# A change to a kernel

A Trainium2 kernel in raw Bass. Each change is traced through the code before it is run; then its result is given, and at the end why.

## The inputs

From the reference program:

~~~python
kernel_name = 'mk_adaln_attn_ffn_d1_seqx_r4_9fc849'
~~~

The reference program's inputs, by name, type and shape:

~~~text
x: float32 [8, 512, 256]
itok_B_0_7: int32 [8]
L0_cond_weight: float32 [8, 256, 256]
L0_cond_bias: float32 [8, 256]
L0_attn_W_Q: float32 [256, 256]
L0_attn_W_K: float32 [256, 256]
L0_attn_W_V: float32 [256, 256]
L0_attn_W_o: float32 [256, 256]
L0_cond2_wi: float32 [1024, 256]
L0_cond2_wo: float32 [256, 1024]
L0_cond2_common_wi_a: float32 [16, 256]
L0_cond2_common_wi_b: float32 [1024, 16]
L0_cond2_common_wo_a: float32 [16, 1024]
L0_cond2_common_wo_b: float32 [256, 16]
L0_cond2_experts_wi_a: float32 [8, 16, 256]
L0_cond2_experts_wi_b: float32 [8, 1024, 16]
L0_cond2_experts_wo_a: float32 [8, 16, 1024]
L0_cond2_experts_wo_b: float32 [8, 256, 16]
L0_ffn_w1: float32 [8, 256, 512]
L0_ffn_b1: float32 [8, 512]
L0_ffn_w2: float32 [8, 512, 512]
L0_ffn_b2: float32 [8, 512]
L0_ffn_w3: float32 [8, 512, 256]
L0_ffn_b3: float32 [8, 256]
L0_ffn_gate_w: float32 [256, 8]
L0_ffn_gate_b: float32 [8]
~~~

## The kernel

This version passes the check below. Parts that the changes do not touch are left out, as marked.

~~~python
from contextlib import ExitStack
import concourse.bass as bass
from concourse import mybir
F32 = mybir.dt.float32
F32R = mybir.dt.float32r
BF16 = mybir.dt.bfloat16
I32 = mybir.dt.int32
U32 = mybir.dt.uint32
ALU = mybir.AluOpType
ACT = mybir.ActivationFunctionType
AX = mybir.AxisListType
P = 128
B, S, D = 8, 512, 256
KD = D // P
TB = S // P
# ... lines 16 to 19 left out
F = 1024
KF = F // P
R = 16
RANK = 2 * R
COPIES = 4
LORA_LOADS, LORA_HIGHS, LORA_LOWS = 4, 6, 4
BASE_PIECES = 8
NE = 8
H = 512
KH = H // P
NT = B * TB
ROW = D + NE
AHEAD = 4
TILES = (2 * B * S + NE * (P - 1)) // P
assert TILES % 2
TW = TILES + TILES % 2
# ... lines 36 to 43 stand in the diff
W_PIECE = 512
W_PIECES = W_ALL // W_PIECE
W_SLOTS = 3
PV_BANK = 6
PAIRS = HEADS // 2
# ... lines 49 to 58 left out
def chunk_at(n):
    return divmod(n, CHUNKS) if 0 <= n < PAIRS * CHUNKS else None
# ... lines 61 to 71 left out
FILLERS = ([(("hid", j), k) for j in range(HID_EARLY, KF) for k in range(KD)] +
           [(("x1", t2), 0) for t2 in range(TB // 2)] + [(("low_o", 0), piece) for piece in range(LOW_PIECES)] +
           [(("h", t), piece) for t in range(TB) for piece in range(H_PIECES)] +
           [(("next", 0), 0), (("next", 0), 1), (("ht", 0), 0), (("next", 1), 0), (("ht", 1), 0), (("next", 1), 1),
            (("gate", 0), 0), (("softmax", 0), 0)])
FILL_COUNTS = [2] * 5 + [1] * 7 + [0] + [1] * 5 + [0, 1, 0, 1, 1, 1, 0] + [2] * 5 + [0, 1, 0, 1]
# ... lines 78 to 86 stand in the diff
            if (leads if name[0] == "next" else feeds)]
def opening(attends, feeds):
    quads = [[(w, 4 * c + pair) for pair in range(4)] for c in range(KD) for w in ("qs", "ks")]
    order = [] if feeds else [("cond", o) for o in range(KD)]
    order += [("q", 0), ("k", 0), ("x1t", 0), ("x1t", 1), ("q", 1), ("k", 1), ("v", 0)]
    order += quads[0] + [("low_i", 0)] + quads[1] + [("hid", 0), ("v", 1)] + quads[2] + [("hid", 1)] + quads[3]
    order += [("hid", j) for j in range(2, HID_EARLY)]
    ours = ("cond", "q", "k", "v", "qs", "ks")
    return [n for n in order if (attends if n[0] in ours else feeds)]
def psum_plan(attends, feeds, leads, routes):
    rings = {"linear": [4, 5, PV_BANK, 0, 1, 2, 3, 7], "score": [0, 1, 2], "filler": [3, 7], "st": [4, 5],
             "pv": [PV_BANK]}
    if not attends:
# ... lines 100 to 108 left out
    for name in opening(attends, feeds):
        take(name, "linear")
    for step in range(STEPS):
        score, late, m, quad, norm, scale = work_at(step) if attends else (None,) * 6
# ... lines 113 to 117 left out
            take(("m", m), "score")
        if norm is not None:
            take(("nn", norm), "score")
        if scale is not None:
            take(("nr", scale), "score")
# ... lines 123 to 129 stand in the diff
    if not attends:
        take(("pre", 1), "filler")
    return plan, uses
assert len(FILL_COUNTS) == STEPS and len(FILLERS) == sum(FILL_COUNTS)
class Round:
    kinds = [(n < B, n > 0, n < B - 1, n > 1) for n in range(B + 1)]
    plans = [psum_plan(*kind) for kind in kinds]
    def __init__(self, n):
        attends, feeds, self.leads, routes = Round.kinds[n]
        self.n = n
        self.b = n if attends else None
        self.p = n - 1 if feeds else None
        self.routed = n - 2 if routes else None
        self.plan = Round.plans[n][0]
        self.opening = opening(attends, feeds)
# ... lines 145 to 151 left out
def build_kernel(nc, xT, x_cond_w, x_cond_b, itok, wq, wk, wv, wo, wi_t, wo_t, lora_at, lora_wb, lora_ao, lora_bo,
                 gate_w, gate_b, w_all, b1, b2, b3, ident, maskd, tri, sel, marks, route_c,
                 tile_c, pads, out):
    hrows = nc.dram_tensor("hrows", [B * S, ROW], F32, kind="Internal").ap()
    id_table = nc.dram_tensor("id_table", [NE * CAP, 1], F32, kind="Internal").ap()
# ... lines 157 to 159 left out
    part_a = ExitStack()
    with outer:
        def sb(name, shape, dt, ctx=outer):
            return ctx.enter_context(nc.sbuf_tensor(name, shape, dt))
        def sem(name):
            return outer.enter_context(nc.semaphore(name))
# ... lines 166 to 169 left out
        itok_sb = sb("itok_sb", [1, B], I32)
# ... lines 171 to 180 left out
        with ExitStack() as weights:
            wst = sb("wst", [P, W_SLOTS, 2, W_ALL], F32R, weights)
# ... lines 183 to 187 left out
        x1t = sb("x1t", [P, KD, S], F32, part_a)
        wc_sb = sb("wc_sb", [P, KD, D], F32, part_a)
        bc_sb = sb("bc_sb", [P, KD], F32, part_a)
        with ExitStack() as shared:
            wq_raw = sb("wq_raw", [P, KD, D], F32, shared)
        wq_low = sb("wq_low", [P, KD, D], F32R, part_a)
        wq_high = sb("wq_high", [P, KD, D], F32R, part_a)
        with ExitStack() as shared:
            wk_raw = sb("wk_raw", [P, KD, D], F32, shared)
        wk_low = sb("wk_low", [P, KD, D], F32R, part_a)
        wk_high = sb("wk_high", [P, KD, D], F32R, part_a)
        with ExitStack() as shared:
            wv_raw = sb("wv_raw", [P, KD, D], F32, shared)
        wv_low = sb("wv_low", [P, KD, D], F32R, part_a)
        wv_high = sb("wv_high", [P, KD, D], F32R, part_a)
        wo_sb = sb("wo_sb", [P, KD, D], F32, part_a)
# ... lines 204 to 220 left out
        wf_high = sb("wf_high", [P, KF, D], F32R, part_a)
        with ExitStack() as shared:
            wf_raw = sb("wf_raw", [P, KF, D], F32, shared)
        wf_low = sb("wf_low", [P, KF, D], F32R, part_a)
# ... lines 225 to 229 left out
        ao_cat = sb("ao_cat", [P, KF, COPIES, RANK], F32R, part_a)
        with ExitStack() as shared:
            bo_raw = sb("bo_raw", [COPIES * RANK, D], F32, shared)
        bo = sb("bo", [COPIES * RANK, D], F32R, part_a)
        with ExitStack() as shared:
            low_i = sb("low_i", [COPIES * RANK, S], F32R, shared)
        low_o = sb("low_o", [COPIES * RANK, S], F32R, part_a)
        with ExitStack() as shared:
            parts = sb("parts", [P, KD, 4, S], F32R, shared)
        hid_high = sb("hid_high", [P, KF, S], F32R, part_a)
# ... lines 240 to 243 left out
        hid_low = sb("hid_low", [P, KF, S], F32R, part_a)
# ... lines 245 to 247 left out
        with ExitStack() as shared:
            bo_top = sb("bo_top", [COPIES * RANK, D], F32R, shared)
            ao_raw = sb("ao_raw", [P, KF, RANK], F32, shared)
        x1_sb = sb("x1_sb", [P, TB, D], F32, part_a)
# ... lines 252 to 260 left out
        ones_b = sb("ones_b", [P, P], BF16, part_a)
        top = sb("top", [P, TB], F32, part_a)
        lg2 = sb("lg2", [P, TB, NE], F32, part_a)
        rk = sb("rk", [P, 2, TB, NE], F32, part_a)
        hot = sb("hot", [P, 2, TB, NE], F32, part_a)
# ... lines 266 to 280 stand in the diff
        run_end = sb("run_end", [1, NE], I32)
        ids = sb("ids", [P, TILES], U32)
        ids_t = sb("ids_t", [P, P], F32)
        count = sb("count", [P, NE], F32)
        count_i = sb("count_i", [P, 2, NE], I32)
# ... lines 286 to 291 left out
        block_f = sb("block_f", [P, 1], F32)
        block_id = sb("block_id", [P, 1], U32)
        starts = sb("starts", [1, TILES, NE - 1], F32)
        expert_f = sb("expert_f", [1, TILES], F32)
        turns = sb("turns", [1, 2, TILES], F32)
# ... lines 297 to 316 stand in the diff
        s_const = sem("s_const")
        s_sel_f = sem("s_sel_f")
        s_sel = sem("s_sel")
        s_mid = sem("s_mid")
        s_x_high = sem("s_x_high")
# ... lines 322 to 348 left out
        s_wpiece = sem("s_wpiece")
        s_whigh = sem("s_whigh")
        s_wlow = sem("s_wlow")
        s_wsplit = sem("s_wsplit")
        s_ends = sem("s_ends")
        s_pads = sem("s_pads")
        s_tile_c = sem("s_tile_c")
        s_hots = sem("s_hots")
        s_put = sem("s_put")
        s_id_put = sem("s_id_put")
        s_block = sem("s_block")
        s_ids_t = sem("s_ids_t")
        s_slots = sem("s_slots")
        s_w = sem("s_w")
        s_bias = sem("s_bias")
        s_gid = sem("s_gid")
        s_xg = sem("s_xg")
        s_wsel = sem("s_wsel")
# ... lines 367 to 380 left out
        def filled(eng, name, rd):
            i, k = rd.plan[name]
            eng.wait_ge(full[i], rd.start(i, k + 1))
# ... lines 384 to 386 left out
        def vacant(eng, name, rd, after=()):
# ... lines 388 to 425 left out
        def _(sp):
# ... lines 427 to 429 left out
            def expert_of(b):
                return sp.value_load(itok_sb[0:1, bass.ds(b, 1)], min_val=0, max_val=NE - 1)
            def load_in(b, e):
                sp.dma_start(x_in[:, :, :], xT[bass.ds(b, 1), :, :, :].rearrange("o p k t -> (o p) k t")
                             ).then_inc(s_in, 16)
                sp.dma_start(wc_sb[:, :, :], x_cond_w[bass.ds(e, 1), :, :, :].rearrange("o p k t -> (o p) k t")
                             ).then_inc(s_in, 16)
                sp.dma_start(bc_sb[:, :], x_cond_b[bass.ds(e, 1), :, :].rearrange("o p k -> (o p) k")
                             ).then_inc(s_in, 16)
            def load_lora(e):
                sp.dma_start(at_raw[:, :, :], lora_at[bass.ds(e, 1), :, :, :].rearrange("o p k r -> (o p) k r")
                             ).then_inc(s_lora, 16)
                sp.dma_start(wb_raw[:, :], lora_wb[bass.ds(e, 1), :, :].rearrange("o r n -> (o r) n")
                             ).then_inc(s_lora, 16)
                sp.dma_start(ao_raw[:, :, :], lora_ao[bass.ds(e, 1), :, :, :].rearrange("o p k r -> (o p) k r")
                             ).then_inc(s_lora, 16)
                sp.dma_start(bo_raw[:, :], lora_bo[bass.ds(e, 1), :, :].rearrange("o r n -> (o r) n")
                             ).then_inc(s_lora, 16)
            def load_res(b):
                sp.dma_start(x1t[:, :, :], xT[bass.ds(b, 1), :, :, :].rearrange("o p k t -> (o p) k t")
# ... lines 450 to 454 left out
            def wait_for(rd, sems, names, values):
                for name, v in zip(names, values):
                    sp.wait_ge(sems[rd.plan[name][0]], v)
                    sp.sem_inc(s_tick, 1)
# ... lines 459 to 468 stand in the diff
                    sp.wait_ge(s_w, 16 * r)
                sp.dma_start(wst[:, (1 - r) % W_SLOTS, :, :].bitcast(F32),
                             wsplit[r:r + 1, :, :, :].rearrange("o p h n -> (o p) h n")).then_inc(s_w, 16)
            def turn(rd, last=False):
                if rd.b is None:
                    filled(sp, ("ks", HEADS // 2 - 1), Round(rd.p))
# ... lines 475 to 480 stand in the diff
                        e_next = expert_of(b1_)
                        if rd.p is None:
                            v_read = value(rd, conds[-1], 1)
                            v_cond = [value(rd, n, 2) for n in conds]
# ... lines 485 to 488 left out
                if rd.p is not None:
# ... lines 490 to 492 left out
                    v_x1 = [value(rd, n, 2) for n in x1s]
# ... lines 494 to 504 left out
                if rd.p is not None:
                    wait_for(rd, free, x1s, v_x1)
                    if rd.b is not None:
                        load_res(rd.b)
# ... lines 509 to 520 stand in the diff
                        load_lora(e)
                    sp.wait_ge(s_hdone, v_hdone)
                    sp.sem_inc(s_tick, 1)
                    sp.dma_start(hrows[bass.ds(p * S, S), :].rearrange("(t p) d -> p t d", p=P),
                                 h_sb[:, :, :]).then_inc(s_hout, 16)
# ... lines 526 to 540 left out
            sp.dma_start(gb_sb[:, :], gate_b.partition_broadcast(P)).then_inc(s_mid, 16)
            sp.dma_start(route_sb[:, :], route_c).then_inc(s_mid, 16)
            sp.dma_start(id_table.rearrange("(n p) o -> n (p o)", p=P), pads).then_inc(s_pads, 16)
            turn(Round(0))
            for b in range(1, B - 1):
                turn(Round(b))
            turn(Round(B - 1), last=True)
# ... lines 548 to 553 stand in the diff
                v_out = sp.snap(v_end + before_c[BL3])
                sp.wait_ge(full[BL3], v_out)
                sp.sem_inc(s_tick, 1)
                load_run(r)
            sp.wait_ge(s_w, 16 * NE)
            sp.wait_ge(s_add, 16 * TILES)
        @block.tensor
        def _(pe):
# ... lines 562 to 565 left out
            def product(rd, n, piece=None):
# ... lines 567 to 582 left out
                elif what in ("q", "k"):
# ... lines 584 to 589 left out
                    w_high, w_low = (wq_high, wq_low) if what == "q" else (wk_high, wk_low)
                    for k in range(KD):
                        for w, x in ((w_high, cond_high), (w_high, cond_low), (w_low, cond_high)):
                            ins = mm(dst()[:, :], w[:, k, m * P:(m + 1) * P], x[:, k, :],
                                     start=(k == 0 and w is w_high and x is cond_high), stop=(k == KD - 1 and w is w_low))
                elif what == "v":
# ... lines 596 to 598 left out
                    for u in range(2):
                        t = 2 * m + u
                        for k in range(KD):
                            for x, w in ((cond_high, wv_high), (cond_high, wv_low), (cond_low, wv_high)):
                                ins = mm(dst()[:, u * D:(u + 1) * D], x[:, k, t * P:(t + 1) * P], w[:, k, :],
                                         start=(k == 0 and x is cond_high and w is wv_high),
                                         stop=(k == KD - 1 and x is cond_low))
                elif what in ("qs", "ks"):
                    c, pair = divmod(m, 4)
                    if pair:
                        return
                    slot = 0 if what == "qs" else 2
# ... lines 611 to 613 left out
                    for u in range(2):
                        for pair in range(4):
                            rows = slice(PART * pair, PART * (pair + 1))
                            ins = mm(at(quad[pair], rd)[:, :], sel_sb[rows, slot + u, :], parts[rows, c, slot + u, :],
# ... lines 618 to 629 left out
                elif what == "low_o":
                    if piece == 0:
                        vacant(pe, n, rd, [("hid", j) for j in range(KF)])
                        pe.wait_ge(s_lora_low, p * LORA_LOWS + 3)
                    per = KF // LOW_PIECES
                    for j in range(per * piece, per * (piece + 1)):
                        for g in (hid_high, hid_low):
                            ins = mm(dst()[:, :], ao_cat[:, j, :, :].rearrange("p c r -> p (c r)"), g[:, j, :],
                                     start=(j == 0 and g is hid_high), stop=(j == KF - 1 and g is hid_low))
                    if piece < LOW_PIECES - 1:
                        return
                elif what == "x1t":
# ... lines 642 to 647 left out
                elif what == "hid":
# ... lines 649 to 660 left out
                elif what == "h":
                    if piece == 0:
                        vacant(pe, n, rd, [("hid", j) for j in range(KF)] if m == 0 else ())
                    per = KF // H_PIECES
                    for j in range(per * piece, per * (piece + 1)):
                        rows = slice(m * P, (m + 1) * P)
                        for g, w in ((hid_high, wf_high), (hid_high, wf_low), (hid_low, wf_high)):
                            mm(dst()[:, 0:D], g[:, j, rows], w[:, j, :],
# ... lines 669 to 671 left out
                    if m == 0:
                        drained(pe, ("low_o", 0), rd)
                        pe.wait_ge(s_lora_low, p * LORA_LOWS + LORA_LOWS)
                    ins = mm(dst()[:, 0:D], low_o[:, m * P:(m + 1) * P], bo[:, :], start=False, stop=True)
# ... lines 676 to 696 left out
                else:
                    vacant(pe, n, rd)
                    for u in range(2):
                        t = 2 * m + u
                        for k in range(KD):
                            ins = nc.tensor.transpose(dst()[:, u * D + k * P:u * D + (k + 1) * P],
                                                      x1t[:, k, t * P:(t + 1) * P], id_f[:, :])
                done(ins, n, rd)
            def turn(rd):
# ... lines 706 to 709 left out
                        pe.wait_ge(s_idb, 1)
                    if p is None and n == ("qs", 0):
                        pe.wait_ge(s_sel, 1)
                    product(rd, n)
                for step in range(STEPS):
# ... lines 715 to 721 stand in the diff
                    if score is not None:
                        g, u = score
                        if u == 0:
                            drained(pe, ("qs", g), rd)
                            drained(pe, ("ks", g), rd)
# ... lines 727 to 776 left out
                    if step == PRE_STEP and rd.routed is not None:
# ... lines 778 to 795 left out
            for b in range(1, B - 1):
                turn(Round(b))
            turn(Round(B - 1))
            turn(Round(B))
            product(Round(B), ("pre", 1))
            pe.wait_ge(s_ids_t, 16)
# ... lines 802 to 805 left out
            def places(j):
                pe.load(s_regs, slots[0:1, bass.ds(j, 1), :].rearrange("p o d -> p (o d)"))
                return [pe.snap(reg, min_val=0, max_val=W_SLOTS - 1) for reg in s_regs[:3]]
            def place_of_tile(j):
                return pe.value_load(slots[0:1, j, 0:1], min_val=0, max_val=W_SLOTS - 1)
            def loads_until(j):
                return pe.value_load(nwait[0:1, bass.ds(j, 1)], min_val=16, max_val=16 * NE)
# ... lines 813 to 821 left out
            def g_trans(j, g, s_g, bt):
                pe.wait_ge(s_g, j + 1)
                pe.wait_ge(free[bt], up(bt, j))
                for k in range(KH):
                    ins = nc.tensor.transpose(bank[bt][:, k * P:(k + 1) * P], g[:, k * P:(k + 1) * P], id_f[:, :])
                ins.then_inc(full[bt], 1)
            def dense(dst, high, low, where, first, width, ks):
                for k in range(ks):
                    cols = slice(first + k * width, first + (k + 1) * width)
                    w_h, w_l = (wst[:, bass.ds(where, 1), part, cols].rearrange("p o n -> p (o n)") for part in (0, 1))
# ... lines 832 to 835 left out
            def layer1(j, where, v_w):
# ... lines 837 to 839 left out
                dense(bank[BL1][:, :], xgt_high, xgt_low, where, W1_AT, H, KD).then_inc(full[BL1], 1)
            def layer2(j, where):
                pe.wait_ge(free[BT1], up(BT1, j) + 1)
                dense(bank[BL2][:, :], g1t_high, g1t_low, where, W2_AT, H, KH).then_inc(full[BL2], 1)
            def layer3(j, where):
                pe.wait_ge(free[BT2], up(BT2, j) + 1)
                pe.wait_ge(free[BL3], up(BL3, j))
                dense(bank[BL3][:, 0:D], g2t_high, g2t_low, where, W3_AT, D, KH).then_inc(full[BL3], 1)
            def step(p, has, buffer):
# ... lines 849 to 853 left out
                if has(p):
                    g_trans(p, g1, s_g1, BT1)
                if has(p - 2):
                    layer3(p - 2, at3)
                if has(p - 1):
                    g_trans(p - 1, g2, s_g2, BT2)
# ... lines 860 to 873 left out
                step(p, lambda j: True, 1)
                step(p + 1, lambda j: True, 0)
            for p in range(TILES - 2, TILES + 2):
                step(p, some, p % 2)
# ... lines 878 to 886 stand in the diff
                if what == "cond" or what == "next" and piece == KD - 1:
                    if m == 0:
                        act.wait_ge(s_in, b * 48 + (48 if what == "cond" else 96))
                    filled(act, n, rd)
                    nc.scalar.activation(cond_high[:, m, :], at(n, rd)[:, :], ACT.Identity, bias=bc_sb[:, m:m + 1]
                                         ).then_inc(s_cond_high, 1)
                    return
                elif what in ("q", "k"):
                    filled(act, n, rd)
                    nc.scalar.copy(parts[:, m, 0 if what == "q" else 2, :], at(n, rd)[:, :]).then_inc(s_hi, 1)
                    return
                elif what == "v":
                    filled(act, n, rd)
                    v_ps = at(n, rd)[:, :].rearrange("p (q a c d) -> p q a c d", a=2, c=4, d=DH)
                    v_to = v_sb[:, 2 * m:2 * m + 2, :, :, :, :].rearrange("p t k c s d -> p (t k) s c d")
                    for half in range(2):
                        ins = nc.scalar.copy(v_to[:, :, 2 * half, :, :], v_ps[:, :, half, :, :])
                elif what == "qs" and m % 2 == 0:
                    filled(act, n, rd)
                    ins = nc.scalar.copy(q_sb[:, m, :], at(n, rd)[:, :])
                elif what == "ks" and m % 2 == 0:
                    filled(act, n, rd)
                    ins = nc.scalar.activation(k_sb[:, m, :], at(n, rd)[:, :], ACT.Identity, bias=marks_sb[:, 0:1])
                elif what == "x1t":
                    drained(act, n, rd)
                    nc.scalar.copy(x_high[:, m, :], x1t[:, m, :]).then_inc(s_x_high, 1)
                    return
                elif what == "low_i":
                    filled(act, n, rd)
# ... lines 916 to 918 left out
                elif what == "low_o":
                    if piece < LOW_PIECES - 1:
                        return
                    filled(act, n, rd)
                    nc.scalar.activation(low_o[:, :], at(n, rd)[:, :], ACT.Identity, scale=2.0).then_inc(s_low_high, 1)
                    return
                elif what == "hid" and piece in (None, KD - 1):
                    filled(act, n, rd)
                    nc.scalar.activation(hid_high[:, m, :], at(n, rd)[:, :], ACT.Relu).then_inc(s_hid_high, 1)
                    return
                elif what == "ht" and m == 1:
                    filled(act, n, rd)
                    ins = nc.scalar.copy(ht_sb[:, 1, :], at(n, rd)[:, :])
# ... lines 932 to 935 left out
                elif what == "x1":
# ... lines 937 to 939 left out
                    filled(act, n, rd)
                    ins = nc.scalar.copy(x1_sb[:, 2 * m:2 * m + 2, :].rearrange("p t d -> p (t d)"), at(n, rd)[:, :])
# ... lines 942 to 944 left out
            def lora_high(p, first, last):
# ... lines 946 to 950 left out
                for dst, src in ((at_cat[:, :, :, :], at_raw[:, :, :].unsqueeze(2).to_broadcast([P, KD, COPIES, RANK])),
                                 (wb_top[rest, :], wb_raw[rest, :]), (wb[0:3 * RANK, :], wb_raw[0:3 * RANK, :]),
                                 (ao_cat[:, :, :, :], ao_raw[:, :, :].unsqueeze(2).to_broadcast([P, KF, COPIES, RANK])),
                                 (bo_top[rest, :], bo_raw[rest, :]), (bo[0:3 * RANK, :], bo_raw[0:3 * RANK, :]))[first:last]:
                    nc.scalar.copy(dst, src).then_inc(s_lora_high, 1)
            def turn(rd):
                b, p = rd.b, rd.p
                for n in rd.opening:
                    if p is None and n == ("q", 0):
                        act.wait_ge(s_const, 16 * N_CONST)
                        nc.scalar.copy(id_b[:, :], id_f[:, :])
                        nc.scalar.copy(tri_b[:, :], tri_f[:, :])
                        nc.scalar.copy(mask_b[:, :], mask_f[:, :]).then_inc(s_idb, 1)
# ... lines 964 to 966 left out
                        nc.scalar.copy(wk_high[:, :, :], wk_raw[:, :, :]).then_inc(s_prep_high, 1)
                        nc.scalar.copy(wv_high[:, :, :], wv_raw[:, :, :]).then_inc(s_prep_high, 1)
                    if p is None and n == ("qs", 0):
                        act.wait_ge(s_sel_f, 32)
                        nc.scalar.copy(id_r[:, :], id_f[:, :])
                        nc.scalar.activation(mm_sb[:, :], sel_f[:, :, :].rearrange("p s c -> p (s c)")[:, 0:MM_COLS],
# ... lines 973 to 986 stand in the diff
                        g, u = late
                        if u == 0 and g >= 3:
                            filled(act, ("pv", (g - 3) // 2), rd)
                        for half in range(2):
                            n = ("st", g, u, half)
                            width = key_tiles_width[u]
                            filled(act, n, rd)
                            taken(nc.scalar.activation(probs_t[:, (2 * g + half) % PT_SLOTS, S * u:S * u + width],
                                                       at(n, rd)[:, 0:width], ACT.Exp), n, rd)
                    if m is not None:
                        n = ("m", m)
                        filled(act, n, rd)
                        for half in range(2):
                            rows = slice(STRIP * half + M_ROW, STRIP * half + M_ROW + 2)
                            ins = nc.scalar.copy(q_sb[rows, m, :], at(n, rd)[rows, :])
# ... lines 1002 to 1004 left out
                    if quad is not None and quad % 2 == 0:
                        n = ("pv", quad)
                        if quad:
                            filled(act, ("nn", quad // 2 - 1), rd)
                        filled(act, n, rd)
# ... lines 1010 to 1019 stand in the diff
                        if step == 0:
                            act.wait_ge(s_mid, 16 * N_MID)
                        high, _, raw = base_piece(step)
                        nc.scalar.copy(high, raw).then_inc(s_base_high, 1)
            turn(Round(0))
            for b in range(1, B - 1):
                turn(Round(b))
            turn(Round(B - 1))
            turn(Round(B))
# ... lines 1029 to 1033 left out
            def high(j, i, dst, n, s_high):
                act.wait_ge(full[i], fl(i, j))
                nc.scalar.copy(dst[:, :, :].rearrange("p k t -> p (k t)"), bank[i][:, 0:n]).then_inc(s_high, 1)
            def step(p, has):
                if has(p):
                    gelu(p, z1, g1, s_z1, s_g1)
                if has(p + 1):
                    high(p + 1, BX, xgt_high, D, s_xh)
                if has(p - 1):
                    gelu(p - 1, z2, g2, s_z2, s_g2)
                if has(p):
                    high(p, BT1, g1t_high, H, s_g1h)
                if has(p - 1):
                    high(p - 1, BT2, g2t_high, H, s_g2h)
            def some(j):
                return 0 <= j < TILES
            high(0, BX, xgt_high, D, s_xh)
# ... lines 1051 to 1056 left out
        def _(dve):
            V = nc.vector
            dve.sem_inc(s_hout, 1)
            def low_part(rd, n):
                what, m = n
                p = rd.p
                if what == "x1t":
                    dve.wait_ge(s_x_high, p * KD + (m + 1))
                    V.tensor_tensor(x_low[:, m, :], x1t[:, m, :], x_high[:, m, :].bitcast(F32), ALU.subtract
# ... lines 1066 to 1094 left out
            def give_slots(rd, m):
                n, q = ("pre", m), rd.p if m else rd.routed
                filled(dve, n, rd)
                begun = route_sb[:, NE:2 * NE]
                link(V.tensor_tensor(pre[:, :, :], at(n, rd)[:, 0:TB * NE].rearrange("p (t e) -> p t e", e=NE),
                                     begun.unsqueeze(1).to_broadcast([P, TB, NE]), ALU.add))
                taken(V.tensor_tensor(begun, begun, at(n, rd)[:, TB * NE:(TB + 1) * NE], ALU.add), n, rd)
                drained(dve, n, rd)
# ... lines 1103 to 1111 stand in the diff
                if what == "cond" or what == "next" and piece == KD - 1:
                    dve.wait_ge(s_cond_high, (b if what == "cond" else b + 1) * KD + (m + 1))
                    ins = V.scalar_tensor_tensor(cond_low[:, m, :], at(n, rd)[:, :], bc_sb[:, m:m + 1],
                                                 cond_high[:, m, :].bitcast(F32), ALU.add, ALU.subtract)
                elif what in ("q", "k"):
                    slot = 0 if what == "q" else 2
                    dve.wait_ge(s_hi, b * (2 * KD) + (2 * m + slot // 2 + 1))
                    filled(dve, n, rd)
                    ins = V.scalar_tensor_tensor(parts[:, m, slot + 1, :], parts[:, m, slot, :].bitcast(F32), -1.0,
                                                 at(n, rd)[:, :], ALU.mult, ALU.add)
                elif what == "qs" and m % 2 == 1:
                    filled(dve, n, rd)
                    ins = V.tensor_copy(q_sb[:, m, :], at(n, rd)[:, :])
                elif what == "ks" and m % 2 == 1:
                    filled(dve, n, rd)
# ... lines 1127 to 1132 left out
                elif what == "low_o":
# ... lines 1134 to 1137 left out
                    ins = V.scalar_tensor_tensor(low_o[rows, :], at(n, rd)[rows, :], 2.0, low_o[rows, :].bitcast(F32),
                                                 ALU.mult, ALU.subtract)
                elif what == "x1t":
                    if m == 0:
                        dve.wait_ge(s_xres, p * 16 + 16)
                    filled(dve, n, rd)
                    ins = V.tensor_tensor(x1t[:, m, :], at(n, rd)[:, :], x1t[:, m, :], ALU.add)
                elif what == "hid" and piece in (None, KD - 1):
                    dve.wait_ge(s_hid_high, p * KF + (m + 1))
                    ins = V.scalar_tensor_tensor(hid_low[:, m, :], at(n, rd)[:, :], 0.0,
                                                 hid_high[:, m, :].bitcast(F32), ALU.max, ALU.subtract)
                elif what == "h" and piece == H_PIECES - 1:
                    if m == 0:
                        dve.wait_ge(s_hout, p * 16 + 1)
                    filled(dve, n, rd)
                    ins = V.tensor_copy(h_sb[:, m, 0:D], at(n, rd)[:, 0:D])
                elif what == "ht" and m == 0:
                    filled(dve, n, rd)
                    ins = V.tensor_copy(ht_sb[:, 0, :], at(n, rd)[:, :])
                elif what == "gate":
                    filled(dve, n, rd)
# ... lines 1159 to 1166 left out
                elif what == "softmax":
# ... lines 1168 to 1172 left out
                    V.tensor_tensor(h_sb[:, :, D:ROW], gexp[:, :, :], ginv[:, :].unsqueeze(2).to_broadcast([P, TB, NE]),
# ... lines 1174 to 1178 left out
            def turn(rd):
# ... lines 1180 to 1191 left out
                    if n is not None:
                        take(rd, n)
                    if before is not None and n != ("low_i", 0):
                        low_part(rd, before)
                for step in range(STEPS):
# ... lines 1197 to 1205 stand in the diff
                    quad = work_at(step - 1)[3]
                    if quad is not None and quad % 2 == 1:
                        n = ("pv", quad)
                        drained(dve, ("pv", quad - 1), rd)
                        filled(dve, n, rd)
# ... lines 1211 to 1214 left out
                    if score is not None:
                        g, u = score
                        for half in range(2):
                            n = ("s", g, u, half)
                            filled(dve, n, rd)
# ... lines 1220 to 1223 left out
                        if u == CHUNKS - 1:
                            drained(dve, ("s", g, u, 1), rd)
                            if g > 0:
                                filled(dve, ("m", g - 1), rd)
# ... lines 1228 to 1231 left out
                    if norm is not None:
                        n = ("nn", norm)
                        filled(dve, n, rd)
# ... lines 1235 to 1242 left out
                    if scale is not None:
                        n = ("nr", scale)
                        filled(dve, n, rd)
# ... lines 1246 to 1248 left out
                    if rd.routed is not None and step == PICK_STEP:
                        pick(rd.routed)
                    if rd.routed is not None and step == PRE_STEP + 1:
# ... lines 1252 to 1266 left out
            for b in range(1, B - 1):
                turn(Round(b))
            turn(Round(B - 1))
            turn(Round(B))
# ... lines 1271 to 1278 left out
            V.memset(ids_t[:, :], float(CAP))
# ... lines 1280 to 1287 left out
            V.tensor_scalar(rest[:, :], ntile[:, :], -1.0, float(CAP // P), ALU.mult, ALU.add)
# ... lines 1289 to 1309 left out
            dve.wait_ge(s_bias, 16 * 3)
            e_regs = [dve.alloc_register(f"dve_expert{d}") for d in range(AHEAD)]
            def experts(j):
                dve.load(e_regs, etab[0:1, bass.ds(max(j, 0), 1) if isinstance(j, int) else bass.ds(j, 1), :]
# ... lines 1314 to 1325 left out
            def x_low_part(j, e, buffer):
                dve.wait_ge(s_xg, 16 * j + 16)
                V.tensor_copy(wsel[:, bass.ds(j, 1)],
                              xg[:, bass.ds(buffer, 1), bass.ds(e + D, 1)].rearrange("p o d -> p (o d)")).then_inc(s_wsel, 1)
                low(j, BX, xgt_low, xgt_high, D, s_xh)
            def add_bias(j, e, bl, z, bias, s_z):
                dve.wait_ge(full[bl], fl(bl, j))
                V.tensor_tensor(z[:, :], bank[bl][:, :], bias[:, bass.ds(e, 1), :].rearrange("p o n -> p (o n)"),
                                ALU.add).then_inc(s_z, 1)
            def step(p, has):
                e = experts(p - 2)
                if has(p):
                    add_bias(p, e[2], BL1, z1, b1_sb, s_z1)
                if has(p + 1):
                    x_low_part(p + 1, e[3], (p + 1) % 2)
                if has(p - 1):
                    add_bias(p - 1, e[1], BL2, z2, b2_sb, s_z2)
                if has(p - 2):
                    dve.wait_ge(full[BL3], fl(BL3, p - 2))
                    V.tensor_tensor(y0[:, :], bank[BL3][:, 0:D], b3_sb[:, bass.ds(e[0], 1), :].rearrange("p o n -> p (o n)"),
                                    ALU.add).then_inc(free[BL3], 1)
                if has(p):
                    low(p, BT1, g1t_low, g1t_high, H, s_g1h)
                if has(p - 2):
# ... lines 1350 to 1352 left out
                    V.tensor_scalar(y_sb[:, bass.ds(p % 2, 1), :].rearrange("p o d -> p (o d)"), y0[:, :], wsel[:, bass.ds(p - 2, 1)], None, ALU.mult).then_inc(s_y, 1)
                if has(p - 1):
                    low(p - 1, BT2, g2t_low, g2t_high, H, s_g2h)
# ... lines 1356 to 1366 left out
        def _(pool):
            nc.gpsimd.memset(ones_b[:, :], 1.0)
            nc.gpsimd.memset(v_sb[:, :, :, :, 1, :].rearrange("p t k c d -> p (t k c) d"), 1.0).then_inc(s_vzero, 1)
            def allowed(rd, g, u, tiles):
                drained(pool, ("st", g, u, 1), rd)
                at_0, at_1 = (PT_AT[kb] // P for kb in tiles)
                for half in range(2):
                    blocks = probs_t[:, (2 * g + half) % PT_SLOTS, :].rearrange("p (n c) -> p n c", c=P)
                    diag = blocks[:, at_0:at_1 + 1:at_1 - at_0, :]
# ... lines 1376 to 1389 stand in the diff
                pool.wait_ge(s_wlow, n + 1)
                for part, src in enumerate((w_high[:, :].bitcast(F32), w_rest[:, :])):
                    pool.dma_start(wsplit[b:b + 1, :, part, cols].rearrange("o p n -> (o p) n"), src
                                   ).then_inc(s_wsplit, 16)
            def put(q, first, last):
                if q < 0:
                    return
                if first == 0:
                    pool.wait_ge(s_put, q + 1)
                    if q == 0:
                        pool.wait_ge(s_pads, 16)
# ... lines 1401 to 1423 stand in the diff
            pool.wait_ge(s_id_put, 16 * PUTS * B)
            nc.gpsimd.indirect_dma_start(
                ids_t[0:TW, :], None, id_table.rearrange("(n p) o -> n (p o)", p=P),
                bass.IndirectOffsetOnAxis(ap=block_id[0:TW, 0:1], axis=0),
                bounds_check=NE * CAP // P - 1, oob_is_err=False).then_inc(s_ids_t, 16)
            pool.wait_ge(free[ID_BANK], before_b[ID_BANK] + 2)
            pool.wait_ge(s_hout, 16 * B + 1)
            pool.wait_ge(s_x1out, 16 * B + 1)
            def gather(j, vj1, buffer):
                nc.gpsimd.tensor_copy(gid[:, :], ids[:, bass.ds(j, 1)]).then_inc(s_gid, 1)
                pool.wait_ge(s_gid, vj1)
                pool.sem_inc(s_tick, 1)
                nc.gpsimd.indirect_dma_start(
                    xg[:, buffer, :], None, hrows,
                    bass.IndirectOffsetOnAxis(ap=gid[:, 0:1], axis=0),
                    bounds_check=B * S - 1, oob_is_err=False).then_inc(s_xg, 16)
            def scatter(j, vj1, buffer):
                nc.gpsimd.tensor_copy(sid[:, :], ids[:, bass.ds(j, 1)]).then_inc(s_sid, 1)
# ... lines 1442 to 1444 left out
                nc.gpsimd.indirect_dma_start(
                    out_rows, bass.IndirectOffsetOnAxis(ap=sid[:, 0:1], axis=0),
                    y_sb[:, buffer, :], None,
                    bounds_check=B * S - 1, oob_is_err=False, compute_op=ALU.add).then_inc(s_add, 16)
# ... lines 1449 to 1486 left out
_OUTS = [((B, S, D), "float32")]
def kernel(**inputs):
# ... lines 1489 to 1497 left out
    def both(name):
        common, own = get("L0_cond2_common_" + name), get("L0_cond2_experts_" + name)
        return _np.stack([_np.concatenate([common, e], axis=common.shape.index(R)) for e in own])
    iota = _np.arange(P, dtype=_np.float32)
    data = {
# ... lines 1503 to 1505 left out
        "itok": get("itok_B_0_7").reshape(1, B),
# ... lines 1507 to 1509 left out
        "wo": chunked(get("L0_attn_W_o").reshape(KD, 2, 4, DH, D).transpose(0, 2, 1, 3, 4).reshape(1, D, D))[0],
# ... lines 1511 to 1518 left out
        "w_all": _np.concatenate([chunked(get("L0_ffn_" + n)).reshape(NE, P, -1) for n in ("w1", "w2", "w3")], axis=2),
        "b1": get("L0_ffn_b1").reshape(NE * H),
        "b2": get("L0_ffn_b2").reshape(NE * H),
        "b3": get("L0_ffn_b3").reshape(NE * D),
# ... lines 1523 to 1525 left out
        "sel": _np.stack([_np.tile(_np.kron(_np.eye(2), _np.kron(rows, _np.eye(DH))), (4, 1))
                          for rows in ([[1, 0, 0, 1]], [[0, 1, 0, 0]], [[1, 1, 0, 0]], [[0, 0, 0, 1]])],
                         axis=1).astype(_np.float32),
        "marks": _np.stack([(iota % STRIP // 2 == M_ROW // 2), (iota % PART < DH), (iota % PART >= DH)],
                           axis=1).astype(_np.float32),
        "route_c": _np.concatenate([_np.tile(_np.concatenate([NE - _np.arange(NE), CAP * _np.arange(NE)]), (P, 1)),
                                    _np.arange(NT)[None, :] * P + _np.arange(P)[:, None]], axis=1).astype(_np.float32),
        "tile_c": _np.concatenate([_np.tile(_np.concatenate([_np.arange(TW), _np.tri(NE).reshape(-1),
                                                             P - 1 - CAP * _np.arange(NE)]), (P, 1)),
                                   _np.arange(P)[:, None]], axis=1).astype(_np.float32),
        "pads": _np.full((NE * CAP // P, P), CAP, _np.float32),
# ... lines 1537 to 1549 left out
~~~

## The check

Each version is built for the chip and then run in the instruction-level simulator with its race detector on. The run must end, and the outputs must be finite and agree with the reference within bounds. A version can fail by a data race, a semaphore race, a deadlock, NaN or inf, wrong values, a read of memory that it has not written, or a refusal by the build. The simulator fills memory that was never written with NaN and refuses most reads of bytes that still belong to an earlier tile.

## Change 1, to the kernel above

~~~diff
--- before.py
+++ after.py
@@ -36,8 +36,8 @@
 CAP = B * S
 PUTS = 2 * TB
 PICK_STEP, PRE_STEP = 24, 26
-PUT_WITH = {5: (0, 3), 6: (3, 6), 7: (6, PUTS)}
-BEHIND_ROUTE = 2400
+LAST_PICK, LAST_PRE = 0, 2
+BEHIND_TABLES = 144
 BIG = 1.0e30
 W1_AT, W2_AT, W3_AT = 0, KD * H, KD * H + KH * H
 W_ALL = W3_AT + KH * D
@@ -78,9 +78,7 @@
 LORA_STEPS = {29: (0, 1), 30: (1, 2), 31: (2, 3), 32: (3, 4), 33: (4, 6)}
 LOW_STEPS = {30: (0, 1), 32: (1, 2), 33: (2, 4)}
 IN_STEPS = PAIRS // 2
-CAST_STEPS = {9: 0, 15: 1, 21: 2, 27: 3, 32: 4}
-CASTS_AFTER = {("x1t", 1): 5, ("hid", 0): 6}
-CAST_EARLY = {1: 7}
+FIRST_PIECES = 4
 def fillers_at(step, feeds, leads):
     first = sum(FILL_COUNTS[:step])
     return [(name, piece) for name, piece in FILLERS[first:first + FILL_COUNTS[step]]
@@ -123,7 +121,7 @@
         for name, piece in fillers_at(step, feeds, leads):
             if piece == 0 and name[0] != "softmax":
                 take(name, "filler")
-        if routes and step == PRE_STEP:
+        if routes and step == (PRE_STEP if attends else LAST_PRE):
             take(("pre", 0), "filler")
         if quad is not None:
             take(("pv", quad), "pv")
@@ -266,15 +264,15 @@
         hots = sb("hots", [P, TB, NE], BF16, part_a)
         pre = sb("pre", [P, TB, NE], F32, part_a)
         slot = sb("slot", [P, 2, TB], F32, part_a)
-        slot_id = sb("slot_id", [P, 2, TB], U32, part_a)
+        slot_id = sb("slot_id", [P, 2, 2, TB], U32, part_a)
         w_rest = sb("w_rest", [P, W_PIECE], F32, part_a)
         w_high = sb("w_high", [P, W_PIECE], F32R, part_a)
         part_a.close()
         weight_space = sb("weight_space", [P, 2 * W_ALL - BEHIND * S], F32)
-        z1 = sb("z1", [P, H], F32)
-        z2 = sb("z2", [P, H], F32)
-        g1 = sb("g1", [P, H], F32)
-        g2 = sb("g2", [P, H], F32)
+        g1t_high = sb("g1t_high", [P, KH, P], F32R)
+        g1t_low = sb("g1t_low", [P, KH, P], F32R)
+        g2t_high = sb("g2t_high", [P, KH, P], F32R)
+        g2t_low = sb("g2t_low", [P, KH, P], F32R)
         etab = sb("etab", [1, TILES, AHEAD], I32)
         slots = sb("slots", [1, TILES, AHEAD], I32)
         nwait = sb("nwait", [1, TILES], I32)
@@ -297,20 +295,20 @@
         place = sb("place", [1, 2, TILES], F32)
         xg = sb("xg", [P, 2, ROW], F32)
         xgt_high = sb("xgt_high", [P, KD, P], F32R)
-        xgt_low = sb("xgt_low", [P, KD, P], F32R)
         gid = sb("gid", [P, 1], U32)
         sid = sb("sid", [P, 1], U32)
         wsel = sb("wsel", [P, TILES], F32)
-        g1t_high = sb("g1t_high", [P, KH, P], F32R)
-        g1t_low = sb("g1t_low", [P, KH, P], F32R)
-        g2t_high = sb("g2t_high", [P, KH, P], F32R)
-        g2t_low = sb("g2t_low", [P, KH, P], F32R)
-        y0 = sb("y0", [P, D], F32)
-        y_sb = sb("y_sb", [P, 2, D], F32)
-        behind_route = sb("behind_route", [P, BEHIND_ROUTE], F32)
+        behind_tables = sb("behind_tables", [P, BEHIND_TABLES], F32)
         b1_sb = sb("b1_sb", [P, NE, H], F32)
         b2_sb = sb("b2_sb", [P, NE, H], F32)
         b3_sb = sb("b3_sb", [P, NE, D], F32)
+        xgt_low = sb("xgt_low", [P, KD, P], F32R)
+        z1 = sb("z1", [P, H], F32)
+        z2 = sb("z2", [P, H], F32)
+        g1 = sb("g1", [P, H], F32)
+        g2 = sb("g2", [P, H], F32)
+        y0 = sb("y0", [P, D], F32)
+        y_sb = sb("y_sb", [P, 2, D], F32)
         full = [sem(f"bank{i}_filled") for i in range(8)]
         free = [sem(f"bank{i}_drained") for i in range(8)]
         s_itok = sem("s_itok")
@@ -459,10 +457,6 @@
             conds = [("cond", o) for o in range(KD)]
             hs = [("h", TB - 1)]
             x1s = [("x1", t2) for t2 in range(TB // 2)]
-            def load_bias():
-                for bias, wide in ((b1, b1_sb), (b2, b2_sb), (b3, b3_sb)):
-                    sp.dma_start(wide[:, :, :].rearrange("p e d -> p (e d)"), bias.partition_broadcast(P)
-                                 ).then_inc(s_bias, 16)
             def load_run(r):
                 sp.wait_ge(s_wsplit, 32 * W_PIECES * (r + 1))
                 if r >= 1:
@@ -475,6 +469,7 @@
                     sp.dma_start(tile_sb[:, :], tile_c).then_inc(s_tile_c, 16)
                     filled(sp, ("pv", QUADS - 1), Round(rd.p))
                     load_run(0)
+                    load_run(1)
                 if rd.b is not None:
                     if not last:
                         b1_ = rd.b + 1 if isinstance(rd.b, int) else sp.snap(rd.b + 1)
@@ -509,12 +504,11 @@
                     sp.dma_start(out[bass.ds(p, 1), :, :].rearrange("o (t p) d -> p (o t) d", p=P),
                                  x1_sb[:, :, :]).then_inc(s_x1out, 16)
                     if rd.b is None:
-                        load_run(1)
-                        for n in x1s:
+                        for n, bias, wide in ((("hid", KF - 1), b1, b1_sb), (("low_o", 0), b3, b3_sb),
+                                              (("h", TB - 1), b2, b2_sb)):
                             filled(sp, n, rd)
-                        load_run(2)
-                        filled(sp, ("h", TB - 1), rd)
-                        load_bias()
+                            sp.dma_start(wide[:, :, :].rearrange("p e d -> p (e d)"), bias.partition_broadcast(P)
+                                         ).then_inc(s_bias, 16)
                     if rd.b is not None:
                         wait_for(rd, full, hs, v_h)
                         sp.wait_ge(s_x1out, 16 * (rd.p + 1) + 1)
@@ -548,6 +542,8 @@
             turn(Round(B))
             sp.wait_ge(s_x1out, 16 * B + 1)
             sp.wait_ge(s_hout, 16 * B + 1)
+            sp.wait_ge(s_ids_t, 16)
+            load_run(W_SLOTS - 1)
             sp.wait_ge(s_ends, 1)
             for r in range(W_SLOTS, NE):
                 v_end = sp.value_load(run_end[0:1, r - W_SLOTS:r - W_SLOTS + 1], min_val=0, max_val=TILES)
@@ -715,7 +711,7 @@
                     if b is None:
                         for n_fill, piece in rd.fillers(step):
                             product(rd, n_fill, piece)
-                        if step == PRE_STEP:
+                        if step == LAST_PRE:
                             product(rd, ("pre", 0))
                         continue
                     score, late, m, quad, norm, scale = work_at(step)
@@ -878,9 +874,6 @@
         @block.scalar
         def _(act):
             act.sem_inc(s_x1out, 1)
-            def cast(b, n):
-                act.wait_ge(s_wpiece, b * (16 * W_PIECES) + 16 * (n + 1))
-                nc.scalar.copy(w_high[:, :], w_rest[:, :]).then_inc(s_whigh, 1)
             def take(rd, n, piece=None):
                 what, m = n
                 b, p = rd.b, rd.p
@@ -973,14 +966,10 @@
                                              ACT.Identity, scale=0.0)
                         nc.scalar.copy(sel_sb[:, :, :], sel_f[:, :, :]).then_inc(s_sel, 1)
                     take(rd, n)
-                    if p is not None and n in CASTS_AFTER:
-                        cast(p, CASTS_AFTER[n])
                 for step in range(STEPS):
                     if b is None:
                         for n_fill, piece in rd.fillers(step):
                             take(rd, n_fill, piece)
-                        if step in CAST_EARLY:
-                            cast(p, CAST_EARLY[step])
                         continue
                     _, late, m, quad, _, _ = work_at(step)
                     if late is not None:
@@ -1010,10 +999,6 @@
                         nc.scalar.activation(ot_sb[:, quad // 2, :], at(n, rd)[:, :], ACT.Identity, scale=marks_sb[:, 1:2])
                         taken(nc.scalar.activation(sums[:, :], at(n, rd)[:, :], ACT.Identity, scale=marks_sb[:, 2:3]),
                               n, rd)
-                    if step in CAST_EARLY and p is not None:
-                        cast(p, CAST_EARLY[step])
-                    if step in CAST_STEPS:
-                        cast(b, CAST_STEPS[step])
                     if step in LORA_STEPS:
                         lora_high(b, *LORA_STEPS[step])
                     if p is None and step < BASE_PIECES:
@@ -1103,9 +1088,9 @@
                 link(V.tensor_tensor(rk[:, :, :, :], hot[:, :, :, :],
                                      pre[:, :, :].unsqueeze(1).to_broadcast([P, 2, TB, NE]), ALU.mult))
                 link(V.tensor_reduce(slot[:, :, :], rk[:, :, :, :], AX.X, ALU.add))
-                if q:
-                    dve.wait_ge(s_id_put, 16 * PUTS * q)
-                V.tensor_copy(slot_id[:, :, :], slot[:, :, :]).then_inc(s_put, 1)
+                if q > 1:
+                    dve.wait_ge(s_id_put, 16 * PUTS * (q - 1))
+                V.tensor_copy(slot_id[:, q % 2, :, :], slot[:, :, :]).then_inc(s_put, 1)
             def take(rd, n, piece=None):
                 what, m = n
                 b, p = rd.b, rd.p
@@ -1197,9 +1182,9 @@
                     if b is None:
                         for n_fill, piece in rd.fillers(step - 1) if step > 0 else ():
                             take(rd, n_fill, piece)
-                        if step == PICK_STEP:
+                        if step == LAST_PICK:
                             pick(rd.routed)
-                        if step == PRE_STEP + 1:
+                        if step == LAST_PRE + 1:
                             give_slots(rd, 0)
                         continue
                     score, _, m, _, norm, scale = work_at(step)
@@ -1376,14 +1361,17 @@
                     ins = nc.gpsimd.affine_select(diag, diag, [[0, 2], [1, P]], ALU.is_ge, 0.0, base=0,
                                                   channel_multiplier=-1)
                 ins.then_inc(s_pmask, 1)
-            def load_piece(b, piece):
+            def load_piece(n):
+                b, piece = divmod(n, W_PIECES)
                 cols = slice(piece * W_PIECE, (piece + 1) * W_PIECE)
-                if b or piece:
-                    pool.wait_ge(s_wsplit, (b * W_PIECES + piece) * 32)
+                if n:
+                    pool.wait_ge(s_wsplit, n * 32)
                 pool.dma_start(w_rest[:, :], w_all[b:b + 1, :, cols].rearrange("o p n -> (o p) n")).then_inc(s_wpiece, 16)
-            def split_piece(b, piece):
-                n = b * W_PIECES + piece
+            def split_piece(n):
+                b, piece = divmod(n, W_PIECES)
                 cols = slice(piece * W_PIECE, (piece + 1) * W_PIECE)
+                pool.wait_ge(s_wpiece, 16 * (n + 1))
+                nc.gpsimd.tensor_copy(w_high[:, :], w_rest[:, :]).then_inc(s_whigh, 1)
                 pool.wait_ge(s_whigh, n + 1)
                 nc.gpsimd.tensor_tensor(w_rest[:, :], w_rest[:, :], w_high[:, :].bitcast(F32), ALU.subtract
                                         ).then_inc(s_wlow, 1)
@@ -1401,23 +1389,29 @@
                 for i in range(first, last):
                     t, c = divmod(i, 2)
                     nc.gpsimd.indirect_dma_start(
-                        id_table, bass.IndirectOffsetOnAxis(ap=slot_id[:, c, t:t + 1], axis=0),
+                        id_table, bass.IndirectOffsetOnAxis(ap=slot_id[:, q % 2, c, t:t + 1], axis=0),
                         route_sb[:, 2 * NE + q * TB + t:2 * NE + q * TB + t + 1], None,
                         bounds_check=NE * CAP - 1, oob_is_err=False).then_inc(s_id_put, 16)
+            for n in range(FIRST_PIECES):
+                load_piece(n)
+                split_piece(n)
             for b in range(B):
                 rd = Round(b)
                 for g in range(PAIRS):
                     allowed(rd, g, 1, (0, 3))
+                    allowed(rd, g, 2, (1, 2))
+                    n = FIRST_PIECES + b * W_PIECES + g // 2
                     if g % 2 == 0:
-                        load_piece(b, g // 2)
+                        load_piece(n)
                     else:
-                        split_piece(b, g // 2)
-                    allowed(rd, g, 2, (1, 2))
-                for piece in range(IN_STEPS, W_PIECES):
-                    load_piece(b, piece)
-                    if piece > IN_STEPS:
-                        put(b - 2, *PUT_WITH[piece])
-                    split_piece(b, piece)
+                        split_piece(n)
+                for k in range(W_PIECES - IN_STEPS):
+                    n = FIRST_PIECES + b * W_PIECES + IN_STEPS + k
+                    if n < NE * W_PIECES:
+                        load_piece(n)
+                    put(b - 2, k * PUTS // 4, (k + 1) * PUTS // 4)
+                    if n < NE * W_PIECES:
+                        split_piece(n)
             for q in (B - 2, B - 1):
                 put(q, 0, PUTS)
             pool.wait_ge(s_block, 1)
~~~

### Trace

1. Hunks in order.
 - Constants: `LAST_PICK, LAST_PRE = 0, 2`, `BEHIND_TABLES = 144`, `FIRST_PIECES = 4`. The cast tables and `PUT_WITH` go.
 - `psum_plan`: `("pre", 0)` moves to step 2 of the round without attention.
 - `slot_id` grows to `[P, 2, 2, TB]`.
 - SBUF after `part_a.close()`: g1t/g2t tiles move forward. z, g, y and `xgt_low` move behind the bias tiles.
 - SP: `load_run(1)` moves earlier, the bias loads are spread, and `load_run(2)` waits for `s_ids_t`.
 - PE and DVE: pick, pre and give_slots come early in the last round.
 - ACT: all casts are removed. Pool: `tensor_copy` into `w_high`.
 - DVE: the `s_id_put` wait drops from q to q-1 batches.
 - Pool: pieces are renumbered by n, and the puts go in twos.

2. Are all pieces still produced? `W_ALL` = 1024 + 2048 + 1024 = 4096, so `W_PIECES` = 8, with 64 pieces in all. The prologue does 0..3. The `quads` lists give 8 pairs, so `IN_STEPS` = 4. Round 0 does 4..7 and then 8..11. Round 3 does 28..31 and 32..35. Round 7 does 60..63, and then `if n < NE * W_PIECES` skips 64..67. Each `load_piece(n)` is followed by one `split_piece(n)`. Closed.

3. Do the piece semaphores hold? The load of n waits `s_wsplit` 32n, which is every earlier store. The copy waits `s_wpiece` 16(n+1), with one load in flight. The subtract waits `s_whigh` n+1, and the stores wait `s_wlow` n+1. `w_high` is rewritten only after the stores counted by 32n. The copy is SBUF to SBUF on GpSimd, and no PSUM operand appears. The removed ACT casts took their `s_wpiece` waits with them, and `s_whigh` has its new incrementer on Pool. Closed.

4. Does the early `("pre", 0)` keep ring order? The plan takes the fillers of step 2 and then pre. PE issues `product` for the fillers of step 2 and then pre. DVE at step 3 takes `rd.fillers(2)` and then runs `give_slots`. The orders agree. `pick(rd.routed)` is at DVE step 0, before it. Round 8 routes 6, whose softmax was taken in round 7. Closed.

5. Can the final rounds deadlock? `give_slots` for q=6 waits `s_id_put` 128·5 = 640, the puts of q=0..4, issued by Pool at the end of b=6. For q=7 it waits 768, the puts of 0..5, issued at the end of b=7. Put 5 needs `s_put` 6, given in round 7. Put 6 needs `s_put` 7, given in round 8 without waiting for put 6. No cycle appears.

6. Is `slot_id` safe by its indices? Batch q uses half `q % 2`. The earlier user of that half is q-2. Its eight DMAs must have read their offsets before `V.tensor_copy(slot_id[:, q % 2, :, :], ...)`. The wait meant to show this is `dve.wait_ge(s_id_put, 16 * PUTS * (q - 1))`.

7. Which increments can meet that wait? Take q=3 in round 5. The wait value is 128·2 = 256, meant as batches 0 and 1. Batch 2 was released by `s_put` 3 in round 4, and Pool issues it at the end of b=4. Pool issues the masks of b=5 after it, and DVE reaches step 27 of round 5 only through attention that uses them. So all of batch 2 is normally issued before this wait, while nothing printed waits on `s_id_put` for its completion or for batch 1's before it.

8. Could another Pool wait order batch 1 before batch 2? The full `put` body is: `if q < 0`, `pool.wait_ge(s_put, q + 1)`, `s_pads` for q=0, then the indirect DMAs. No `s_id_put` wait stands between batches. The `s_wsplit` and `s_wpiece` waits between them count other DMAs, of the same queue. The Trainium skill's DMA page says that DMAs through one engine are not ordered in their writes, and that two DMAs in flight sharing one semaphore can fill each other's count. If nothing holds batch 2 until batch 1 is complete, 256 can be made of 7 finished DMAs of batch 1 plus one of batch 2 (128 + 112 + 16 = 256).

9. Did the old wait have this property? It waited 128q. At that point the puts of q had not been released, since they need `s_put` q+1, which follows the wait. Every issued DMA on the semaphore was counted, so no foreign increment could stand in. The new wait loses that closure.
 The printed `load_run` shows the guarded form: `sp.wait_ge(s_w, 16 * r)` before the next DMA on `s_w`. No such line guards `s_id_put`.

10. Does SP's early `load_run(1)` overwrite live bytes? It writes `wst` slot (1-1)%3 = 0 after `("pv", QUADS - 1)` is filled. The tensors laid over slot 0 are in left-out lines. `weight_space` has 2·W_ALL − BEHIND·S floats, the size of the tail of one slot, which fits attention buffers lying under slots 0 and 1. Whether a tensor read after pv, such as `ot_sb`, lies there cannot be formed. Open, not a finding.

11. `load_run(2)` now follows `s_ids_t`, which needs all `s_id_put` counts and `s_block`. Neither depends on `s_w`, so no cycle appears. The bias loads follow fills of `hid`, `low_o` and `h` in filler order, and `s_bias` still totals 48 against `16 * 3`. The tensors beneath them are partly left out. The moved z, g and y tiles now lie behind the bias tiles, and their first writes are in the expert phase after the last round.

12. Weighing. The piece pipeline, the ring order and the absence of deadlock close on printed lines. The fault that follows from printed lines is the relaxed `s_id_put` wait: increments of batch q-1 can meet a wait meant for batches up to q-2 where batch q-2 is still incomplete. It would arise in the normal schedule of round 4 (q=2, value 128, batches 0 and 1 both issued) if batch 0 were still incomplete. The overlays under `load_run(1)` and the bias loads rank lower, since their deciding lines are left out. The forecast is a semaphore race, with doubt left over whether the detector treats one Pool queue's completions as ordered.

Verdict before the run: it fails with a semaphore race (chance of passing: 38 in 100).

### Result

The version failed with a semaphore race.

~~~text
SemaphoreRace: DVE (I-12878) waits for semaphore $158 s_id_put >= 768, which can be met by Pool (I-14419) (incremented it to 656), Pool (I-14422) (incremented it to 672), Pool (I-14425) (incremented it to 688), Pool (I-14428) (incremented it to 704), Pool (I-14431) (incremented it to 720), Pool (I-14434) (incremented it to 736), Pool (I-14437) (incremented it to 752), Pool (I-14440) (incremented it to 768) and also by Pool (I-14444) (incremented it to 784), Pool (I-14447) (incremented it to 800), Pool (I-14450) (incremented it to 816), Pool (I-14453) (incremented it to 832), Pool (I-14456) (incremented it to 848), Pool (I-14459) (incremented it to 864), Pool (I-14462) (incremented it to 880), Pool (I-14465) (incremented it to 896): on hardware the wait may pass after either.
~~~

## Trying a fix

Steps 6 to 9 found it: DVE's `s_id_put` wait for q=7 is 768, counting batch 5 (656 to 768), while unguarded batch 6 supplies 784 to 896. `put` must wait for 16·PUTS·q before batch q; restoring DVE's old count would undo double-buffered `slot_id`.

~~~diff
--- before.py
+++ after.py
@@ -1387,4 +1387,6 @@
                     if q == 0:
                         pool.wait_ge(s_pads, 16)
+                    else:
+                        pool.wait_ge(s_id_put, 16 * PUTS * q)
                 for i in range(first, last):
                     t, c = divmod(i, 2)
~~~

Pool starts batch q only after all 128·q earlier increments. Batch 6's increments then follow those that DVE's 768 counts, and the same holds for every q. The new wait needs only DMAs Pool has already issued, so it adds no cycle, and the total of 1024 is unchanged. The remaining doubt is a hidden race in the moved tiles, `load_run(1)` or the bias loads, whose overlays are partly left out. Chance of passing: 80 in 100.

The patched version passed the check.

The run confirms that the added `put` wait closes the reported race, though it was not run on a chip, and that no other fault shows. The patch cures the fault: when DVE waits for 768, batch 6 can add nothing until batch 5 is complete. It gives up the overlap of one batch's puts with the next, as for batches 5, 6 and 7 at the end, and keeps both halves of `slot_id`. It did not test the earlier rounds' waits apart.

## Why change 1 failed

The rule comes from the message and from the Trainium skill's DMA page: two DMAs in flight on one semaphore can fill each other's count. An increment that a wait does not count is safe when it is ordered after that wait or after the increments that the wait counted.

Before the change the first of these held: batch q was released by `s_put` q+1, which followed DVE's wait. The patch supplies the second.

On a chip the count does not prove batch 5 complete. Harm needs `slot_id` overwritten before its offsets are read, and nothing shown here fixes when an indirect DMA reads them, so harm is unclear.

The trace in hindsight. The forecast was right. Steps 7 to 9 decided it. Step 12 places the race in "the normal schedule of round 4", and steps 7 and 8 work it through for q=3; the message names only the wait for q=7, and the earlier rounds' waits, which DVE had passed before it, were not reported, so the race was not there. They also differ: between earlier batches Pool waits on `s_wsplit` for DMAs issued after the older batch, while at the end of b=7 the pieces are skipped and batches 5 and 6 have no such wait between them. Step 8 sets those waits aside as covering other DMAs without weighing that difference.

Step 5 held the numbers of the reported case but used them only against deadlock. Steps 10 and 11 rested on left-out overlays; the patched version keeps those `load_run` and bias lines and passes, which closes the doubt for the simulator only. The doubt whether the detector orders one Pool queue's completions is settled for batches 5 and 6 only: it does not order those.

To carry over. When a buffer written from one engine and read by DMAs is doubled and its wait relaxed by one batch, check whether the newer batch increments the same semaphore; if it can be in flight at the wait while the counted batches are still incomplete, give each half its own semaphore or hold the newer batch until the older ones have completed.
